# Conditional row loading for the expert loop: the first load into the transposed-input buffer, the unit predicate, and initialising the narrow row buffer

A Trainium2 kernel in Tile, reviewed for correctness before it was run.

## The reference

~~~python
import numpy as np
import jax
import jax.numpy as jnp
def _softmax(x, axis=-1):
    return jax.nn.softmax(x, axis=axis)
def _gelu(x):
    return jax.nn.gelu(x, approximate=True)
def _silu(x):
    return jax.nn.silu(x)
def _sigmoid(x):
    return jax.nn.sigmoid(x)
def _layernorm(x, axis=-1, eps=1e-05):
    m = jnp.mean(x, axis=axis, keepdims=True)
    v = jnp.var(x, axis=axis, keepdims=True)
    return (x - m) / jnp.sqrt(v + eps)
def _scatter_add(tgt, idx, src, axis=0):
    return tgt.at[idx].add(src)
def _segment_sum(src, seg, n):
    return jax.ops.segment_sum(src, seg, n)
kernel_name = 'mk_gnn_ffn_d1_gnn_r16_0338d9'
def setup_inputs(seed: int=0):
    np.random.seed(seed)
    _w = jnp.asarray
    def _rec_inputs():
        import jax
        import jax.numpy as jnp
        _gk = jax.random.key(seed)
        x = -0.000364 + 1 * jax.random.normal(jax.random.fold_in(_gk, 1), (625, 768), jnp.float32)
        src = jax.random.randint(jax.random.fold_in(_gk, 2), (20000,), 0, 625, jnp.int32)
        dst = jax.random.randint(jax.random.fold_in(_gk, 3), (20000,), 0, 625, jnp.int32)
        _o = jnp.argsort(dst, stable=True)
        src = src[_o]
        dst = dst[_o]
        return (x, src, dst)
    x, src, dst = _rec_inputs()
    def _L0_gnn_setup():
        import jax, jax.numpy as jnp
        import numpy as np
        N_NODES = 1250
        N_EDGES = 10000
        IN_DIM = 768
        HID = 256
        HEADS = 4
        OUT_DIM = 768
        LN_EPS = 1e-05
        def _add_self_loops(edge_index, n):
            loop = jnp.arange(n, dtype=edge_index.dtype)
            return jnp.concatenate([edge_index, jnp.stack([loop, loop])], axis=1)
        def gat_conv(x, edge_index, W, a_src, a_dst, bias, heads, out_ch, concat):
            n = x.shape[0]
            ei = _add_self_loops(edge_index, n)
            src, dst = (ei[0], ei[1])
            xl = (x @ W).reshape(n, heads, out_ch)
            alpha_src = jnp.einsum('nhc,hc->nh', xl, a_src)
            alpha_dst = jnp.einsum('nhc,hc->nh', xl, a_dst)
            e = jax.nn.leaky_relu(alpha_src[src] + alpha_dst[dst], 0.2)
            m = jax.ops.segment_max(e, dst, num_segments=n)
            e = jnp.exp(e - m[dst])
            s = jax.ops.segment_sum(e, dst, num_segments=n)
            alpha = e / (s[dst] + 1e-16)
            msg = xl[src] * alpha[:, :, None]
            out = jax.ops.segment_sum(msg, dst, num_segments=n)
            out = out.reshape(n, heads * out_ch) if concat else out.mean(axis=1)
            return out + bias
        def layer_norm(x, g, b):
            mu = jnp.mean(x, axis=-1, keepdims=True)
            var = jnp.var(x, axis=-1, keepdims=True)
            return (x - mu) * jax.lax.rsqrt(var + LN_EPS) * g + b
        key = jax.random.key(seed)
        ks = jax.random.split(key, 16)
        s = 0.02
        HC = HID * HEADS
        return {'x': jax.random.normal(ks[0], (N_NODES, IN_DIM), jnp.float32), 'edge_index': jax.random.randint(ks[1], (2, N_EDGES), 0, N_NODES, jnp.int64 if jax.config.jax_enable_x64 else jnp.int32), 'W1': jax.random.normal(ks[2], (IN_DIM, HC), jnp.float32) * s, 'a_src1': jax.random.normal(ks[3], (HEADS, HID), jnp.float32) * s, 'a_dst1': jax.random.normal(ks[4], (HEADS, HID), jnp.float32) * s, 'b1': jnp.zeros((HC,), jnp.float32), 'g1': jnp.ones((HC,), jnp.float32), 'be1': jnp.zeros((HC,), jnp.float32), 'Wr1': jax.random.normal(ks[5], (IN_DIM, HC), jnp.float32) * s, 'br1': jnp.zeros((HC,), jnp.float32), 'W2': jax.random.normal(ks[6], (HC, OUT_DIM), jnp.float32) * s, 'a_src2': jax.random.normal(ks[7], (1, OUT_DIM), jnp.float32) * s, 'a_dst2': jax.random.normal(ks[8], (1, OUT_DIM), jnp.float32) * s, 'b2': jnp.zeros((OUT_DIM,), jnp.float32), 'g2': jnp.ones((OUT_DIM,), jnp.float32), 'be2': jnp.zeros((OUT_DIM,), jnp.float32), 'Wr2': jax.random.normal(ks[9], (HC, OUT_DIM), jnp.float32) * s, 'br2': jnp.zeros((OUT_DIM,), jnp.float32)}
    _L0_gnn_all = _L0_gnn_setup()
    _L0_gnn_in = {k: v for k, v in _L0_gnn_all.items() if k in ('W1', 'a_src1', 'a_dst1', 'b1', 'g1', 'be1', 'Wr1', 'br1', 'W2', 'a_src2', 'a_dst2', 'b2', 'g2', 'be2', 'Wr2', 'br2')}
    del _L0_gnn_all
    def _L0_ffn_setup():
        import jax, jax.numpy as jnp
        import numpy as np
        B, T, D = (2, 1024, 768)
        H, HS = (12, 64)
        E, K = (8, 1)
        DF = 4 * D
        EPS = 1e-05
        def _ln(x, g, b):
            mu = jnp.mean(x, axis=-1, keepdims=True)
            var = jnp.mean(jnp.square(x - mu), axis=-1, keepdims=True)
            return (x - mu) * jax.lax.rsqrt(var + EPS) * g + b
        key = jax.random.key(seed)
        ks = jax.random.split(key, 12)
        s = 0.02
        return {'x': jax.random.normal(ks[0], (B, T, D), dtype=jnp.float32), 'ln1_g': jnp.ones((D,), jnp.float32), 'ln1_b': jnp.zeros((D,), jnp.float32), 'ln2_g': jnp.ones((D,), jnp.float32), 'ln2_b': jnp.zeros((D,), jnp.float32), 'Wq': jax.random.normal(ks[1], (H, D, HS), jnp.float32) * s, 'Wk': jax.random.normal(ks[2], (H, D, HS), jnp.float32) * s, 'Wv': jax.random.normal(ks[3], (H, D, HS), jnp.float32) * s, 'Wp': jax.random.normal(ks[4], (D, D), jnp.float32) * s, 'bp': jnp.zeros((D,), jnp.float32), 'Wg': jax.random.normal(ks[5], (D, E), jnp.float32) * s, 'W1': jax.random.normal(ks[6], (E, D, DF), jnp.float32) * s, 'b1': jnp.zeros((E, DF), jnp.float32), 'W2': jax.random.normal(ks[7], (E, DF, D), jnp.float32) * s, 'b2': jnp.zeros((E, D), jnp.float32)}
    _L0_ffn_all = _L0_ffn_setup()
    _L0_ffn_in = {k: v for k, v in _L0_ffn_all.items() if k in ('ln1_g', 'ln1_b', 'ln2_g', 'ln2_b', 'Wq', 'Wk', 'Wv', 'Wp', 'bp', 'Wg', 'W1', 'b1', 'W2', 'b2')}
    del _L0_ffn_all
    return {'x': x, 'src': src, 'dst': dst, 'L0_gnn_W1': _L0_gnn_in['W1'], 'L0_gnn_a_src1': _L0_gnn_in['a_src1'], 'L0_gnn_a_dst1': _L0_gnn_in['a_dst1'], 'L0_gnn_b1': _L0_gnn_in['b1'], 'L0_gnn_g1': _L0_gnn_in['g1'], 'L0_gnn_be1': _L0_gnn_in['be1'], 'L0_gnn_Wr1': _L0_gnn_in['Wr1'], 'L0_gnn_br1': _L0_gnn_in['br1'], 'L0_gnn_W2': _L0_gnn_in['W2'], 'L0_gnn_a_src2': _L0_gnn_in['a_src2'], 'L0_gnn_a_dst2': _L0_gnn_in['a_dst2'], 'L0_gnn_b2': _L0_gnn_in['b2'], 'L0_gnn_g2': _L0_gnn_in['g2'], 'L0_gnn_be2': _L0_gnn_in['be2'], 'L0_gnn_Wr2': _L0_gnn_in['Wr2'], 'L0_gnn_br2': _L0_gnn_in['br2'], 'L0_ffn_ln1_g': _L0_ffn_in['ln1_g'], 'L0_ffn_ln1_b': _L0_ffn_in['ln1_b'], 'L0_ffn_ln2_g': _L0_ffn_in['ln2_g'], 'L0_ffn_ln2_b': _L0_ffn_in['ln2_b'], 'L0_ffn_Wq': _L0_ffn_in['Wq'], 'L0_ffn_Wk': _L0_ffn_in['Wk'], 'L0_ffn_Wv': _L0_ffn_in['Wv'], 'L0_ffn_Wp': _L0_ffn_in['Wp'], 'L0_ffn_bp': _L0_ffn_in['bp'], 'L0_ffn_Wg': _L0_ffn_in['Wg'], 'L0_ffn_W1': _L0_ffn_in['W1'], 'L0_ffn_b1': _L0_ffn_in['b1'], 'L0_ffn_W2': _L0_ffn_in['W2'], 'L0_ffn_b2': _L0_ffn_in['b2']}
def reference(x, src, dst, L0_gnn_W1, L0_gnn_a_src1, L0_gnn_a_dst1, L0_gnn_b1, L0_gnn_g1, L0_gnn_be1, L0_gnn_Wr1, L0_gnn_br1, L0_gnn_W2, L0_gnn_a_src2, L0_gnn_a_dst2, L0_gnn_b2, L0_gnn_g2, L0_gnn_be2, L0_gnn_Wr2, L0_gnn_br2, L0_ffn_ln1_g, L0_ffn_ln1_b, L0_ffn_ln2_g, L0_ffn_ln2_b, L0_ffn_Wq, L0_ffn_Wk, L0_ffn_Wv, L0_ffn_Wp, L0_ffn_bp, L0_ffn_Wg, L0_ffn_W1, L0_ffn_b1, L0_ffn_W2, L0_ffn_b2):
    import jax
    import jax.numpy as jnp
    def _L0_gnn_ref(x, edge_index, W1, a_src1, a_dst1, b1, g1, be1, Wr1, br1, W2, a_src2, a_dst2, b2, g2, be2, Wr2, br2):
        import jax, jax.numpy as jnp
        import numpy as np
        N_NODES = 1250
        N_EDGES = 10000
        IN_DIM = 768
        HID = 256
        HEADS = 4
        OUT_DIM = 768
        LN_EPS = 1e-05
        def _add_self_loops(edge_index, n):
            loop = jnp.arange(n, dtype=edge_index.dtype)
            return jnp.concatenate([edge_index, jnp.stack([loop, loop])], axis=1)
        def gat_conv(x, edge_index, W, a_src, a_dst, bias, heads, out_ch, concat):
            n = x.shape[0]
            ei = _add_self_loops(edge_index, n)
            src, dst = (ei[0], ei[1])
            xl = (x @ W).reshape(n, heads, out_ch)
            alpha_src = jnp.einsum('nhc,hc->nh', xl, a_src)
            alpha_dst = jnp.einsum('nhc,hc->nh', xl, a_dst)
            e = jax.nn.leaky_relu(alpha_src[src] + alpha_dst[dst], 0.2)
            m = jax.ops.segment_max(e, dst, num_segments=n)
            e = jnp.exp(e - m[dst])
            s = jax.ops.segment_sum(e, dst, num_segments=n)
            alpha = e / (s[dst] + 1e-16)
            msg = xl[src] * alpha[:, :, None]
            out = jax.ops.segment_sum(msg, dst, num_segments=n)
            out = out.reshape(n, heads * out_ch) if concat else out.mean(axis=1)
            return out + bias
        def layer_norm(x, g, b):
            mu = jnp.mean(x, axis=-1, keepdims=True)
            var = jnp.var(x, axis=-1, keepdims=True)
            return (x - mu) * jax.lax.rsqrt(var + LN_EPS) * g + b
        h0 = x
        h = gat_conv(x, edge_index, W1, a_src1, a_dst1, b1, HEADS, HID, True)
        h = layer_norm(h, g1, be1)
        h = jax.nn.relu(h)
        h = h + (h0 @ Wr1 + br1)
        h1 = h
        h = gat_conv(h, edge_index, W2, a_src2, a_dst2, b2, 1, OUT_DIM, False)
        h = layer_norm(h, g2, be2)
        h = h + (h1 @ Wr2 + br2)
        return h
    def _L0_ffn_ref(x, ln1_g, ln1_b, ln2_g, ln2_b, Wq, Wk, Wv, Wp, bp, Wg, W1, b1, W2, b2):
        import jax, jax.numpy as jnp
        import numpy as np
        B, T, D = (2, 1024, 768)
        H, HS = (12, 64)
        E, K = (8, 1)
        DF = 4 * D
        EPS = 1e-05
        def _ln(x, g, b):
            mu = jnp.mean(x, axis=-1, keepdims=True)
            var = jnp.mean(jnp.square(x - mu), axis=-1, keepdims=True)
            return (x - mu) * jax.lax.rsqrt(var + EPS) * g + b
        b, t, d = x.shape
        h = _ln(x, ln1_g, ln1_b)
        q = jnp.einsum('btd,hds->bhts', h, Wq)
        k = jnp.einsum('btd,hds->bhts', h, Wk)
        v = jnp.einsum('btd,hds->bhts', h, Wv)
        scores = jnp.einsum('bhts,bhus->bhtu', q, k) * d ** (-0.5)
        causal = jnp.tril(jnp.ones((t, t), dtype=bool))
        scores = jnp.where(causal, scores, -jnp.inf)
        att = jax.nn.softmax(scores, axis=-1)
        out = jnp.einsum('bhtu,bhus->bhts', att, v)
        out = out.transpose(0, 2, 1, 3).reshape(b, t, d)
        x = x + out @ Wp + bp
        h2 = _ln(x, ln2_g, ln2_b).reshape(-1, d)
        gate_logits = h2 @ Wg
        w, sel = jax.lax.top_k(gate_logits, K)
        w = jax.nn.softmax(w.astype(jnp.float32), axis=-1).astype(x.dtype)
        n = h2.shape[0]
        combine = jnp.zeros((n, Wg.shape[1]), x.dtype).at[jnp.arange(n)[:, None], sel].add(w)
        hid = jax.nn.relu(jnp.einsum('nd,edf->enf', h2, W1) + b1[:, None, :])
        y = jnp.einsum('enf,efd->end', hid, W2) + b2[:, None, :]
        moe = jnp.einsum('ne,end->nd', combine, y)
        return x + moe.reshape(b, t, d)
    edge_index = jnp.stack([src, dst])
    x = x + _L0_gnn_ref(_layernorm(x, axis=-1), edge_index, L0_gnn_W1, L0_gnn_a_src1, L0_gnn_a_dst1, L0_gnn_b1, L0_gnn_g1, L0_gnn_be1, L0_gnn_Wr1, L0_gnn_br1, L0_gnn_W2, L0_gnn_a_src2, L0_gnn_a_dst2, L0_gnn_b2, L0_gnn_g2, L0_gnn_be2, L0_gnn_Wr2, L0_gnn_br2)
    x = x + _L0_ffn_ref(_layernorm(x, axis=-1)[None], L0_ffn_ln1_g, L0_ffn_ln1_b, L0_ffn_ln2_g, L0_ffn_ln2_b, L0_ffn_Wq, L0_ffn_Wk, L0_ffn_Wv, L0_ffn_Wp, L0_ffn_bp, L0_ffn_Wg, L0_ffn_W1, L0_ffn_b1, L0_ffn_W2, L0_ffn_b2)[0]
    return x
_drawn_inputs = setup_inputs
def setup_inputs(seed=0):
    import zlib
    import numpy as np
    out = dict(_drawn_inputs(seed))
    spreads = {'L0_gnn_b1': (0.0, 0.1),
     'L0_gnn_g1': (1.0, 0.2),
     'L0_gnn_be1': (0.0, 0.1),
     'L0_gnn_br1': (0.0, 0.1),
     'L0_gnn_b2': (0.0, 0.1),
     'L0_gnn_g2': (1.0, 0.2),
     'L0_gnn_be2': (0.0, 0.1),
     'L0_gnn_br2': (0.0, 0.1),
     'L0_ffn_ln1_g': (1.0, 0.2),
     'L0_ffn_ln1_b': (0.0, 0.1),
     'L0_ffn_ln2_g': (1.0, 0.2),
     'L0_ffn_ln2_b': (0.0, 0.1),
     'L0_ffn_bp': (0.0, 0.1),
     'L0_ffn_b1': (0.0, 0.269),
     'L0_ffn_b2': (0.0, 0.1)}
    factors = {'L0_ffn_Wq': 8.0, 'L0_ffn_Wk': 8.0, 'L0_gnn_a_dst2': 3.244}
    for name, (base, spread) in spreads.items():
        noise = np.random.default_rng([zlib.crc32(name.encode()), seed]).standard_normal(out[name].shape)
        drawn = base * np.exp(spread * noise) if base else spread * noise
        out[name] = jnp.asarray(drawn.astype(out[name].dtype))
    for name, factor in factors.items():
        out[name] = (out[name] * factor).astype(out[name].dtype)
    return out
~~~

## The kernel before

This version read memory that it had not written, or went out of bounds:

~~~text
RuntimeError: Attempt to read data for sbuf tensor xid_71 (id: 6) accessed memory that's partially uninitialized
~~~

Parts that the change does not touch are left out, as marked.

~~~python
from contextlib import ExitStack, nullcontext
import concourse.bass as bass
import concourse.tile as tile
from concourse import mybir
from concourse.bass import ds
from concourse.masks import make_identity
from concourse._compat import with_exitstack
F32 = mybir.dt.float32
F16 = mybir.dt.float16
BF16 = mybir.dt.bfloat16
I32 = mybir.dt.int32
U32 = mybir.dt.uint32
AF = mybir.ActivationFunctionType
OP = mybir.AluOpType
AX = mybir.AxisListType
PSUM = bass.MemoryType.PSUM
DRAM = bass.MemoryType.DRAM
N = 625
R = 125
T = N // R
XR = 120
D = 768
KD = D // 128
HC = 1024
KH = HC // 128
HEADS, HID = 4, 256
NE = 20000
EJ = NE // R
GJ = 4
G = EJ // GJ
GE = R * GJ
MAXIN = GE - 1
SH = (N + 1) // 2
FIELD = 4096.0
PART = 16
ROUND = 12582912.0
H, HS = 12, 64
E, DF = 8, 3072
B = 128
NS = E + N // B
SHUFFLE = (0, 3, 2, 4, 1, 5, 6, 7)
Q = 32
U = B // Q + 1
TA = 3
RE = 640
NR = E * RE + 2 * B
FC = 1024
NFC = DF // FC
NK = DF // 128
BH = E * NK // 2
BLK = FC // 128
NEG = -1.0e30
EPS = 1e-5
ORDER = mybir.DependencyInfo(mybir.DependencyClass.Sync, mybir.DependencyReason.DATA)
# ... lines 55 to 57 left out
def gnn_moe_kernel(ctx: ExitStack, tc: tile.TileContext, p, out):
    nc = tc.nc
    const = ctx.enter_context(tc.tile_pool(name="const", bufs=1))
    keep = ctx.enter_context(tc.tile_pool(name="keep", bufs=1))
    small = ctx.enter_context(tc.tile_pool(name="small", bufs=4))
    dram = ctx.enter_context(tc.tile_pool(name="dram", bufs=1, space=DRAM))
    early = ctx.enter_context(ExitStack())
    wp = early.enter_context(tc.tile_pool(name="wp", bufs=4))
    xg = dram.tile([NR, D], F32, name="xg")
    xr = dram.tile([NR, D + 1], F32, name="xr")
    xid_all = keep.tile([128, T, D + 1], F32, name="xid")
    xid = xid_all[:R]
    x = xid[:, :, :D]
    bT_all = keep.tile([128, E * NK], F32, name="bT_all")
    nc.gpsimd.iota(xid.bitcast(I32)[:, :, D:D + 1].rearrange("p t o -> p (t o)"),
                   pattern=[[R, T]], base=0, channel_multiplier=1)
    def wload(name, k, n, src):
        w = wp.tile([128, 3072], F32, tag="w", name=name)
# ... lines 76 to 85 left out
    ident = const.tile([128, 128], F32, name="ident")
    make_identity(nc, ident)
    eps = const.tile([128, 1], F32, name="eps")
    nc.vector.memset(eps, EPS)
    eps2 = const.tile([128, 1], F32, name="eps2")
    nc.vector.memset(eps2, EPS * EPS)
    nc.scalar.activation(small.tile([R, 1], F32, name="sd"), eps[:R], AF.Sqrt)
    before32 = const.tile([R, R], F32, name="before32")
# ... lines 94 to 96 left out
    before = const.tile([R, R], BF16, name="before")
    nc.vector.tensor_copy(before, before32)
    ones = const.tile([R, R], BF16, name="ones")
    nc.vector.memset(ones, 1.0)
    idr = ident[:R, :R]
    def norm_stats(a, n):
        st = small.tile([R, 2, 6], F32, name="st")
        for i in range(2):
            nc.vector.bn_stats(st[:, i, :], a[:, i * (n // 2):(i + 1) * (n // 2)])
        mv = small.tile([R, 2], F32, name="mv")
        nc.vector.bn_aggr(mv, st.rearrange("p a b -> p (a b)"))
        sd = small.tile([R, 1], F32, name="sd")
        nc.scalar.activation(sd, mv[:, 1:2], AF.Sqrt, bias=eps[:R])
        rs = small.tile([R, 1], F32, name="rstd")
# ... lines 111 to 121 left out
    with tc.tile_pool(name="gnn", bufs=1) as gp:
        C = gp.tile([R, T, N], F32, name="C")
        yT = gp.tile([128, T * D], F32, tag="yT", name="yT")[:, :KD * N]
        yT = yT.rearrange("p (k n) -> p k n", k=KD)
        xl = gp.tile([R, T, HC], F32, tag="xl", name="xl1")
        rows = gp.tile([R, HEADS, N], F32, tag="rows", name="rows1")
        al = gp.tile([R, 2, T, HEADS], F32, tag="al", name="al1")
        def load_bc(tag, v, n, eng=nc.gpsimd):
            b = gp.tile([B, D if tag == "bc4" else HC], F32, tag=tag, name=tag)
            eng.dma_start(b[:, :n], row_bcast(v, n))
            return b[:R, :n]
        def residual(t):
            pr = gp.tile([R, HC], F32, name="pr", bufs=3)
# ... lines 135 to 140 left out
        def lifted(rows, al, t, h):
            z = gp.tile([R, N], F32, name="z", bufs=4)
            nc.scalar.activation(z, rows[:, h, :], AF.Identity, bias=al[:, 1, t, h:h + 1])
            nc.vector.scalar_tensor_tensor(z, z, 0.2, z, op0=OP.mult, op1=OP.max)
            return z
        with tc.tile_pool(name="oneh", bufs=12) as op_, \
                tc.tile_pool(name="cps", bufs=1, space=PSUM) as cps_, \
                tc.tile_pool(name="pps", bufs=3, space=PSUM) as pps:
            bb = []
            flat = op_.tile([2 * G, GE + MAXIN], F32, name="flat", bufs=1)
# ... lines 151 to 168 left out
            for i in range(2):
                bb.append(op_.tile([BH, 128], F32, name=f"bb{i}", bufs=1))
                nc.gpsimd.dma_start(bb[i], p["L0_ffn_b1"].rearrange("e (k p) -> (e k) p", p=128)
                                    [i * BH:(i + 1) * BH, :])
            def etile(shape, name, dtype=F32):
                return op_.tile([R] + shape, dtype, name=name, bufs=1)
# ... lines 175 to 179 left out
            cps = cps_.tile([R, T, 512], F32, name="cps")
# ... lines 181 to 184 left out
            def step(at, on_act):
                o = op_.tile([R, SH + 1], F16, name="step")
                if on_act:
                    nc.scalar.activation(o, iota[:, :SH + 1], AF.Sign, bias=at, scale=-1.0)
                else:
                    nc.vector.tensor_scalar(o, iota[:, :SH + 1], at, 2.0, op0=OP.is_lt, op1=OP.mult)
                return o
            made = []
            def target(n, at, weight):
                o = op_.tile([R, n], F16, name=f"oh{n}", bufs=12 if n == R else 2)
                with tc.issue_after(made[0].ins) if made else nullcontext():
                    m = nc.vector.tensor_scalar(o, iota[:, :n], at, weight, op0=OP.is_equal,
                                                op1=OP.mult)
# ... lines 198 to 218 left out
            pt = pps.tile([128, 512], F32, tag="p1", name="pt")
# ... lines 220 to 226 left out
            pt0 = pps.tile([128, 512], F32, tag="p1", name="pt0")
# ... lines 228 to 233 left out
            tli = op_.tile([1, G], I32, name="tli", bufs=1)
# ... lines 235 to 241 left out
            def overlaps():
                cnt = etile([T - 1], "cntg")
                for t in range(1, T):
                    below = op_.tile([R, G], F32, name="below", bufs=2)
# ... lines 246 to 253 left out
                for i, a in enumerate((past, upper, dst)):
                    r = etile([T - 1, GJ], f"rest{i}")
                    for t in range(T - 1):
                        m = op_.tile([R, GJ, G], F32, name="m_", bufs=2)
# ... lines 258 to 264 left out
            oki = op_.tile([1, 1], I32, name="oki", bufs=1)
            def examine():
                nc.vector.tensor_copy(flat[:G, GE:], ahead)
                bad = op_.tile([G, 2], F32, name="bad", bufs=1)
                for i, (d, op) in enumerate(((1, OP.is_gt), (MAXIN, OP.is_equal))):
                    m = op_.tile([G, GE], F32, name="wrong", bufs=1)
# ... lines 271 to 273 left out
                one32 = op_.tile([G, 1], F32, name="one32", bufs=1)
                nc.vector.memset(one32, 1.0)
                ptot = pps.tile([128, 512], F32, tag="p1", name="ptot")
# ... lines 277 to 280 left out
            def units():
                for t in range(T):
                    y = y0 if t == 0 else norm(t, made[-1])
                    for k in range(0, KD, 3):
                        tp = pps.tile([128, 4, 128], F32, tag="p1", name="tpy")
# ... lines 286 to 290 left out
                    for i in range(2):
                        pp = pps.tile([128, 512], F32, tag="p1", name="pp1")
# ... lines 293 to 297 left out
                    for h in range(HEADS):
                        c = slice(h * HID, (h + 1) * HID)
                        for k, b in enumerate((bs, bd)):
                            junk = op_.tile([R, HID], F32, name="junk", bufs=2)
# ... lines 302 to 305 left out
                    tp = pps.tile([128, 4, 128], F32, tag="p1", name="tpa1")
                    for h in range(HEADS):
                        nc.tensor.transpose(tp[:R, h, :R],
                                            al[:, 0, t, h:h + 1].to_broadcast([R, R]), idr)
                    nc.scalar.copy(rows[:, :, cols(t)], tp[:R, :, :R])
                yield
                for i in range(2):
                    pp = pps.tile([128, 512], F32, tag="p1", name="ppr")
# ... lines 314 to 316 left out
            def expert_biases():
                tb = pps.tile([128, 512], F32, tag="p1", name="tb")
# ... lines 319 to 321 left out
            def norm(t, after):
                with tc.issue_after(after.ins):
                    mu, rs = norm_stats(x[:, t, :], D)
                y = op_.tile([R, D], F32, name="y", bufs=2)
# ... lines 326 to 355 left out
            def decode(t, acc=False):
                d = op_.tile([R, SH], F32, name="d", bufs=2)
                nc.scalar.copy(d, cps[:, t, 1:SH + 1])
                nc.vector.tensor_tensor(d, cps[:, t, :SH], d, op=OP.subtract)
                hi = op_.tile([R, SH], F32, name="hi", bufs=2)
                nc.vector.tensor_scalar(hi, d, 1.0 / FIELD, ROUND, op0=OP.mult, op1=OP.add)
                if acc:
# ... lines 363 to 365 left out
                    nc.vector.tensor_add(C[:, t, SH:], C[:, t, SH:], hi[:, :last])
                else:
                    nc.scalar.activation(C[:, t, SH:], hi[:, :last], AF.Identity, bias=unround)
                    nc.vector.scalar_tensor_tensor(C[:, t, :last], C[:, t, SH:], -FIELD, d[:, :last],
                                                   op0=OP.mult, op1=OP.add)
                    nc.vector.tensor_copy(C[:, t, last:SH], d[:, last:])
            for t in range(T):
                decode(t)
            zs = [lifted(rows, al, 0, h) for h in range(HEADS)]
            ok = nc.values_load(oki[0:1, 0:1], min_val=0, max_val=1)
            made.clear()
# ... lines 377 to 392 left out
        sx = right.enter_context(tc.tile_pool(name="sx", bufs=1, side="right", reuse_waits="tile"))
        l1g = load_vector(sx.tile([B, D], F32, tag="xa", name="l1g"), p["L0_ffn_ln1_g"])
        l1b = load_vector(sx.tile([B, D + 1], F32, tag="ra", name="l1b")[:, :D], p["L0_ffn_ln1_b"])
        norms = keep.tile([R, T, 4], F32, name="norms")
        with tc.tile_pool(name="gw", bufs=2, reuse_waits="tile") as gw, \
                tc.tile_pool(name="gps", bufs=2, space=PSUM, reuse_waits="tile") as ps, \
                tc.tile_pool(name="hps", bufs=2, space=PSUM, reuse_waits="tile") as hps:
            def psum_half():
                return hps.tile([128, 512], F32, name="ph")
            def turn(dst, src, k, t):
                tp = ps.tile([128, 8, 128], F32, tag="p2", name="tp")
# ... lines 404 to 406 left out
            class Messages:
                def __init__(self, t, heads):
                    self.t, self.heads = t, heads
                    self.neg = gw.tile([R, N], F32, name="neg", bufs=1)
                    nc.vector.tensor_scalar(self.neg, C[:, t, :], 0.0, NEG, op0=OP.is_equal,
                                            op1=OP.mult)
                    self.tot = small.tile([R, HEADS], F32, name="tot")
                    self.z, self.zT, self.agg = {}, {}, None
                def weigh(self, h, rows, al, z=None):
                    z = z if z is not None else lifted(rows, al, self.t, h)
                    m = small.tile([R, 2], F32, name="m")
                    nc.vector.tensor_tensor_reduce(z, z, self.neg, scale=1.0, scalar=-3.0e38,
# ... lines 419 to 425 left out
                def turn(self, h):
                    tp = ps.tile([128, 8, 128], F32, tag="p2", name="tpz")
# ... lines 428 to 430 left out
                    self.zT[h] = gw.tile([R, T, R], F32, name="zT")
                    nc.scalar.copy(self.zT[h], tp[:R, :T, :R])
                def gather(self, h, pieces, xl, tag="acc"):
                    if self.agg is None:
                        self.agg = ps.tile([128, 8, 128] if tag == "p2" else [128, 1024], F32,
                                           tag=tag, name="agg", bufs=1 if tag == "acc" else 2)
                        if tag == "p2":
                            self.agg = self.agg.rearrange("p a b -> p (a b)")
# ... lines 439 to 443 left out
                def inverse(self):
                    inv = small.tile([R, HEADS], F32, name="inv")
# ... lines 446 to 456 left out
            h1T = gw.tile([128, KH, N], F32, name="h1T", bufs=1)
            msgs = {0: Messages(0, HEADS)}
            for h in range(HEADS):
                msgs[0].weigh(h, rows, al, zs[h])
            def project_residual(t):
                res[t] = residual(t)
# ... lines 463 to 466 left out
            def messages(t, between=None):
# ... lines 468 to 470 left out
                for h in range(HEADS):
                    this.turn(h)
                    if then:
                        then.weigh(h, rows, al)
                    if h:
                        this.gather(h - 1, [((h - 1) * HID, (h - 1) * HID, HID)], xl)
                if between is not None:
                    turn(h1T, between, KH, t - 1)
                h = HEADS - 1
                this.gather(h, [(h * HID, h * HID, HID)], xl)
                inv = this.inverse()
                hw = gw.tile([R, HC], F32, tag="hw", name="hw1")
# ... lines 483 to 489 left out
            def project(t):
# ... lines 491 to 496 left out
                for s, b in enumerate((as2, ad2)):
                    junk = gw.tile([R, HC], F32, tag="hw", name="junk")
# ... lines 499 to 509 left out
            xl2 = gp.tile([128, T * D], F32, tag="yT", name="xl2")[:R]
            xl2 = xl2.rearrange("p (t d) -> p t d", t=T)
            al2 = gp.tile([R, 2, T, HEADS], F32, name="al2")
# ... lines 513 to 517 left out
            nc.scalar.activation(small.tile([R, 1], F32, name="sd"), eps[:R], AF.Exp)
# ... lines 519 to 533 left out
            rows2 = gp.tile([R, HEADS, N], F32, tag="rows", name="rows2")
            tp = ps.tile([128, 8, 128], F32, tag="p2", name="tpa")
# ... lines 536 to 541 left out
            def finish2(t):
                m = msgs.pop(t)
                inv = m.inverse()
                hw = gw.tile([R, HC], F32, tag="hw", name="hw2")
# ... lines 546 to 551 left out
            def messages2(t):
                if t + 1 < T:
                    msgs[t + 1].turn(0)
                if t + 3 < T:
                    weigh2(t + 3)
                msgs[t].gather(0, [(0, 0, 384), (512, 384, 384)], xl2, "p2" if t % 2 else "acc")
                with tc.issue_after(msgs[t].weighed.ins):
                    nc.vector.tensor_add(x[:, t, :], x[:, t, :], br2)
# ... lines 560 to 574 left out
    pos = [keep.tile([R, 1], I32, name=f"pos{t}") for t in range(T)]
    nblk = keep.tile([1, 1], I32, name="nblk")
    table = keep.tile([1, 2, NS + 1], I32, name="table")
    first = keep.tile([1, 1], I32, name="first")
    sxt = right.enter_context(tc.tile_pool(name="sxt", bufs=1, side="right", reuse_waits="tile"))
    xaT = sxt.tile([128, KD, B], F32, name="xaT")
    pool, SP, PE = mybir.EngineType.Pool, mybir.EngineType.SP, mybir.EngineType.PE
    rt = ctx.enter_context(ExitStack())
    ap = rt.enter_context(tc.tile_pool(name="rt", bufs=1, side="right", reuse_waits="tile"))
    with tc.tile_pool(name="att", bufs=1, reuse_waits="tile") as a1, \
            tc.tile_pool(name="aw", bufs=3, reuse_waits="tile") as aw, \
            tc.tile_pool(name="aps", bufs=2, space=PSUM, reuse_waits="tile") as ps:
        bp, l2g, l2b = (load_vector(ap.tile([B, D], F32, tag=n, name=n), p["L0_ffn_" + m])
                        for n, m in (("bp", "bp"), ("l2g", "ln2_g"), ("l2b", "ln2_b")))
        wg = ap.tile([128, KD, E], F32, name="wg")
        nc.gpsimd.dma_start(wg, p["L0_ffn_Wg"].rearrange("(k p) e -> p k e", p=128))
        zt = ap.tile([B, D + 1], F32, tag="zt", name="zt")
        nc.vector.memset(zt[:, :D], 0.0)
        nc.gpsimd.iota(zt.bitcast(I32)[:, D:D + 1], pattern=[[0, 1]], base=N, channel_multiplier=0)
        def head_weights(name, w, which=(0, 1)):
            got = []
            for i in which:
                t_ = wp.tile([128, 3072], F32, tag="w", name=f"{name}{i}")
# ... lines 598 to 604 left out
        def turn(dst, src, k, t):
            for a in range(0, k, 3):
                tp = ps.tile([128, 512], F32, tag="tp", name="tp")
# ... lines 608 to 612 left out
        xx = ap.tile([R, T, D], F32, name="xx")
        hT = ap.tile([128, KD, N], F32, tag="xT", name="hT")
# ... lines 615 to 618 left out
        def first_norm(t):
            st = small.tile([R, 2, 6], F32, name="st1")
# ... lines 621 to 627 left out
            hw = aw.tile([R, D], F32, tag="eT0" if t % 2 else "e", name="h", bufs=1)
# ... lines 629 to 632 left out
        for t in range(T):
            with tc.high_priority() if t < T - 1 else nullcontext():
                hw = first_norm(t)
            turn(hT, hw, KD, t)
        xa = sx.tile([B, D], F32, tag="xa", name="xa")
        ra = sx.tile([B, D + 1], F32, tag="ra", name="ra")
        later = a1.tile([R, N], F32, name="later")
# ... lines 640 to 642 left out
        v = a1.tile([R, T, D], F32, name="v")
        w = head_weights("L0_ffn_Wv", p["L0_ffn_Wv"])
        for t in range(T):
            for i in range(2):
                pp = ps.tile([128, 512], F32, tag="p1", name="pv")
                for c in range(KD):
                    nc.tensor.matmul(pp[:R, :384], hT[:, c, cols(t)], w[i][:, c, :],
                                     start=(c == 0), stop=(c == KD - 1))
                done = (nc.scalar.copy if i else nc.vector.tensor_copy)(
                    v[:, t, i * 384:(i + 1) * 384], pp[:R, :384])
        wq, wk = [], []
# ... lines 654 to 660 left out
        for i in range(2):
            wpj.append(a1.tile([128, KD, 384], F32, name=f"wpj{i}"))
# ... lines 663 to 665 left out
        for buf, w in ((xg, D), (xr, D + 1)):
            v_ = buf.rearrange("(p b) d -> p b d", b=nb)
            for b in range(0, nb, 8):
                n = min(8, nb - b)
                s = nc.sync.dma_start(v_[:, b:b + n, :], zt[:, None, :w].to_broadcast([B, n, w]))
                tc.add_manual_dep(s.ins, v_done.ins.name, ORDER)
        h2 = ap.tile([R, T, D], F32, tag="xT", name="h2")
        lg = ap.tile([R, T, E], F32, name="lg")
        aT = a1.tile([128, KD, N], F32, tag="aT", name="aT")
        qk = {}
        def queries_keys(j):
            i, c0 = j // 3, (j % 3) * 128
            qk[j] = [aw.tile([128, N], F32, name=n, bufs=2) for n in ("qT", "kT")]
            for dst, w, scale in ((qk[j][0], wq[i], D ** -0.5), (qk[j][1], wk[i], 1.0)):
                for a, b in ((0, SH), (SH, N)):
                    pp = ps.tile([128, 512], F32, tag="p1", name="pq")
# ... lines 682 to 696 left out
        def weigh(j, part, apart=False):
            at, bank = places(part), places(part, 512)
            qT, kT = qk[j]
            sc = [ps.tile([128, 1024], F32, tag="sc", name="sc")[:R] for h in range(2)]
# ... lines 701 to 708 left out
            e = aw.tile([R, 2, 8 * R], F32, tag="e", name="e", bufs=1)
            of = aw.tile([R, 3, T, 2], F32, name="of")
# ... lines 711 to 718 left out
            for t in part:
# ... lines 720 to 727 left out
                if not apart:
                    done = divide(t)
            return divide if apart else done
        def turn_probs(j, part, tag, both=False):
            e, at = weights.pop((j, part)), places(part)
            blocks = [(t, h, u) for t in part for h in range(2) for u in range(t + 1)]
            eT = aw.tile([128, len(blocks), R], F32, tag=f"eT{tag}", name="eT", bufs=1)[:R]
            for k in range(0, len(blocks), 4):
                tp = ps.tile([128, 512], F32, tag="p1" if both and k >= 8 else "tp", name="tpe")
                some = blocks[k:k + 4]
                for i, (t, h, u) in enumerate(some):
                    nc.tensor.transpose(tp[:R, i * R:(i + 1) * R],
                                        e[:, h, at[t]][:, cols(u)], idr)
                (nc.scalar.copy if k % 8 else nc.vector.tensor_copy)(
                    eT[:, k:k + len(some), :],
                    tp[:R, :len(some) * R].rearrange("p (u t) -> p u t", t=R))
            for k, b in enumerate(blocks):
                turned[(j,) + b] = eT[:, k, :]
        def mix(j, tiles, tag="p1"):
            for some in tiles:
                o = ps.tile([128, 512], F32, tag=tag, name="o")
                t0 = min(some)
                for t in some:
                    for u in range(t + 1):
                        for h in range(2):
                            c = (2 * j + h) * HS
                            nc.tensor.matmul(o[h * HS:(h + 1) * HS, (t - t0) * R:(t - t0 + 1) * R],
                                             v[:, u, c:c + HS], turned.pop((j, t, h, u)),
                                             start=(u == 0), stop=(u == t))
                (nc.scalar.copy if len(some) > 1 else nc.vector.tensor_copy)(
                    aT[:, j, t0 * R:(t0 + len(some)) * R], o[:, :len(some) * R])
        def tile_turned(src, dst):
            for k in range(0, KD, 3):
                tp = ps.tile([128, 512], F32, tag="tp", name="tp")
# ... lines 762 to 766 left out
        def turn_rows(dst, src, ps, part, copy):
            k0, k1 = ((0, 4), (4, KD))[part]
            tp = ps.tile([128, 512], F32, tag="tp", name="tpx").rearrange("p (k r) -> p k r", k=4)
# ... lines 770 to 774 left out
        def project(t, i, cs):
            if cs[0] == 0:
                po[t, i] = ps.tile([128, 512], F32, tag="p1", name="po")
# ... lines 778 to 780 left out
            if cs[-1] == KD - 1:
                xv = xx[:, t, i * 384:(i + 1) * 384]
                nc.vector.tensor_add(xv, xv, po.pop((t, i))[:R, :384])
                if i == 0:
                    stats[t] = small.tile([R, 2, 6], F32, name="st")
                nc.vector.bn_stats(stats[t][:, i, :], xv)
                if i == 1:
                    mv = small.tile([R, 2], F32, name="mv")
                    nc.vector.bn_aggr(mv, stats[t].rearrange("p a b -> p (a b)"))
                    sd = small.tile([R, 1], F32, name="sd")
                    nc.scalar.activation(sd, mv[:, 1:2], AF.Sqrt, bias=eps[:R])
                    stats[t] = mv, sd
        def second_norm(t):
# ... lines 794 to 797 left out
            rs = small.tile([R, 1], F32, name="rstd")
# ... lines 799 to 801 left out
        def gate_turn(t):
            h2T = ap.tile([B, D + 1], F32, tag="zt", name="h2T")
            h2T = h2T[:, :KD * R].rearrange("p (k t) -> p k t", k=KD)
            h2Ts[t] = tile_turned(h2[:, t, :], h2T)
        def gate(t):
            h2T = h2Ts.pop(t)
            pl = ps.tile([128, 512], F32, tag="tp", name="pl")
# ... lines 809 to 813 left out
        ef = ap.tile([R, T], F32, name="ef")
        ei = ap.tile([R, T], I32, name="ei")
        oh = ap.tile([R, T, E], BF16, name="oh")
        io8 = ap.tile([R, E], F32, name="io8")
        nc.gpsimd.iota(io8, pattern=[[1, E]], base=0, channel_multiplier=0,
                       allow_small_or_imprecise_dtypes=True)
        origin = ap.tile([R, 1], F32, name="origin")
        def best(a):
            mx = small.tile([R, 8], F32, name="mx")
            nc.vector.max(mx, a)
            mi = small.tile([R, 8], U32, name="mi")
# ... lines 825 to 830 left out
        def choose_first():
            pc = ps.tile([128, 512], F32, tag="tp", name="pc")
            nc.tensor.matmul(pc[:R, :E], ones, oh[:, 0, :], start=True, stop=True)
            c0 = small.tile([R, E], F32, name="c0")
# ... lines 835 to 838 left out
        def scatter(buf, src, t):
# ... lines 840 to 842 left out
            for q in scatters.setdefault(id(buf), []):
                tc.declare_no_dep(s.ins, q.ins, reason="other rows")
            scatters[id(buf)].append(s)
        def send(t):
            pk = ps.tile([128, 512], F32, tag="tp", name="pk")
            for s in range(t + 1):
                nc.tensor.matmul(pk[:R, :E], before if s == t else ones, oh[:, s, :],
                                 start=(s == 0), stop=(s == t))
            rank = small.tile([R, E], F32, name="rank")
            slot = small.tile([R, 1], F32, name="slot")
# ... lines 853 to 945 left out
    def piece(ew, l, c):
        (w2 if l else w1)[c] = ew.tile([128, FC // 128, D] if l else [128, KD, FC], F32,
                                       name=f"ew{l}_{c}")
    def load_half(to, e, c, k, **cond):
        return nc.sync.dma_start(to, W1[ds(e, 1), :, c * FC:(c + 1) * FC]
                                 .rearrange("o (p k) f -> p (o k) f", p=128)[:, k:k + 3], **cond)
    def load_piece(e, l, c, **cond):
        if l:
            of_e = W2[ds(e, 1), c * FC:(c + 1) * FC, :].rearrange(
                "o (k two p) d -> two p (o k) d", two=2, p=128)
            to = w2[c].rearrange("p (k two) d -> two p k d", two=2)
            return [nc.sync.dma_start(to[i], of_e[i], **cond) for i in range(2)]
        return [load_half(w1[c][:, k:k + 3, :], e, c, k, **cond) for k in range(0, KD, 3)]
    ewa = ctx.enter_context(tc.tile_pool(name="ewa", bufs=1, reuse_waits="tile"))
    mw = ctx.enter_context(tc.tile_pool(name="mw", bufs=2, reuse_waits="tile"))
    sp = ctx.enter_context(tc.tile_pool(name="sps", bufs=2, space=PSUM, reuse_waits="tile"))
    routing = ctx.enter_context(ExitStack())
    ps = routing.enter_context(tc.tile_pool(name="rps", bufs=1, space=PSUM, reuse_waits="tile"))
# ... lines 964 to 967 left out
    hb = [mw.tile([128, 512], F32, name=f"hb{i}", bufs=1) for i in range(2)]
    hT = [mw.tile([128, 4, 128], F32, name=f"hT{c}", bufs=1) for c in range(2 * NFC)]
    pw = [sp.tile([128, 512], F32, name=f"pw{i}", bufs=1) for i in range(2)]
    rw = mw.tile([B, D + 1], F32, name="rw", bufs=1)
    iw, iq = (mw.tile([B, 1], I32, name=n, bufs=1) for n in ("iw", "iq"))
    def biases(e):
        bT = mw.tile([128, NK], F32, name="bT")
        of_e = bT_all.rearrange("p (e k) -> p e k", k=NK)[:, ds(e, 1), :]
        return bT, nc.vector.tensor_copy(bT, of_e.rearrange("p o k -> p (o k)"))
    def load_first(e, new):
        with tc.manual_schedule(engines={SP}):
            for c in range(NFC):
                load_piece(e, 0, c, cond=new)
    def load_second(e, new):
        with tc.manual_schedule(engines={SP}):
            for c in range(NFC):
                load_piece(e, 1, c, cond=new)
    class Wide:
        def __init__(self, M, xT, bT):
            self.M, self.xT, self.bT = M, xT, bT
            self.P = P = B // M
            self.C = 512 if P == 1 else FC // P
            self.n = DF // (self.C * P)
            self.K = self.C // 128
        def block(self, c, g, k):
            return 2 * k + c % 2 if self.P == 1 else g * self.K + k
        def into(self, c):
            M, P, C = self.M, self.P, self.C
            ph = sp.tile([128, 512], F32, name="ph")
            if P == 1:
                w = w1[c // 2].rearrange("p k (j two f) -> p k two j f", two=2, f=128)[:, :, None, c % 2]
            else:
                w = w1[c].rearrange("p k (g j f) -> p k g j f", g=P, f=128)
            for k in range(KD):
# ... lines 1002 to 1007 left out
        def turn(self, c):
            M = self.M
            tp = sp.tile([128, 4, 128], F32, tag="tp", name="tph")
            for k in range(self.K):
                nc.tensor.transpose(tp[:, k, :], hb[c % 2][:, k * 128:(k + 1) * 128], ident)
            for k in range(self.K):
                for g in range(self.P):
                    f = self.block(c, g, k) + (c // 2 if self.P == 1 else c) * BLK
                    r = slice(g * M, (g + 1) * M)
                    self.made = nc.scalar.activation(hT[c][:, k, r], tp[:, k, r], AF.Relu,
                                                     bias=self.bT[:, f:f + 1])
        def out_of(self, c):
            M, P, K, n = self.M, self.P, self.K, self.n
            w = w2[c // 2 if P == 1 else c]
            order = [(k, i) for k in sorted(range(K), key=lambda k: self.block(c, 0, k) % 2)
                     for i in range(2)]
            for k, i in sorted(order, key=lambda o: o[1]) if c == n - 1 else order:
                for g in range(P):
                    mm = nc.tensor.matmul(
# ... lines 1027 to 1037 left out
        def end(self):
# ... lines 1039 to 1044 left out
            return mm
    def prepare(rows, idx, M):
        nc.vector.tensor_copy(idx[:M], rows.bitcast(I32)[:M, D:D + 1])
    def add_up(rows, py, M):
        P = B // M
        yv = rows[:M, :D].rearrange("p (i c) -> p i c", i=2)
        w = 384 * min(P, 4) // 4
        for i in range(2):
            for g in range(P):
                for cc in range(4 // P):
                    cs = slice(cc * w, (cc + 1) * w)
                    nc.vector.tensor_add(yv[:, i, cs], yv[:, i, cs], py[i][g * M:(g + 1) * M, cs])
    def scatter_out(rows, idx, M):
        return nc.gpsimd.indirect_dma_start(
            out=out, out_offset=bass.IndirectOffsetOnAxis(ap=idx[:M], axis=0),
            in_=rows[:M, :D], in_offset=None, bounds_check=N - 1, oob_is_err=False)
    def first_step(xT, bT, rows):
        wide = Wide(B, xT, bT)
        with tc.manual_schedule(engines={PE}):
# ... lines 1064 to 1081 left out
        with tc.issue_after(wide.copied.ins):
            turn_next()
            prepare(rows, iw, B)
        add_up(rows, pw, B)
        scatter_out(rows, iw, B)
        yield wide.made
    first_a = nc.values_load(first[0:1, 0:1], engines=[mybir.EngineType.DVE], min_val=0, max_val=E - 1)
# ... lines 1089 to 1105 left out
    pc = ps.tile([128, 512], F32, tag="p1", name="cnt")
# ... lines 1107 to 1110 left out
    def row8(name, *shape, tag=None):
        return ap.tile([1, *shape], F32, name=name, tag=tag or name)
# ... lines 1113 to 1177 left out
    who = row8("who", NS)
    v.tensor_reduce(who, sel, AX.X, OP.add)
    real = row8("real", NS)
    v.tensor_scalar(real, who, float(E), None, op0=OP.is_lt)
    v.tensor_scalar_min(who, who, float(E - 1))
    v.tensor_tensor(sel, ioe, who[:, :, None].to_broadcast([1, NS, E]), op=OP.is_equal)
    its = row8("its", 5, NS)
    for i, a in enumerate((base, n_first, odd, number, done)):
        m = row8(f"its{i}", NS, E, tag="itsof")
        v.tensor_mul(m, sel, a[:, None, :].to_broadcast([1, NS, E]))
        v.tensor_reduce(its[:, i, :], m, AX.X, OP.add)
    begin, n_first, odd, its_number, from_row = (its[:, i, :] for i in range(5))
    loc = row8("loc", 3, NS)
    at, u, w_ = (loc[:, i, :] for i in range(3))
    v.tensor_sub(at, ios[:, :, 0], begin)
    v.scalar_tensor_tensor(u, who, 0.0, real, op0=OP.is_gt, op1=OP.mult)
    v.scalar_tensor_tensor(tabf[:, 1, :NS], at, 0.0, u, op0=OP.is_equal, op1=OP.mult)
    v.scalar_tensor_tensor(u, at, 0.0, n_first, op0=OP.is_equal, op1=OP.mult)
    v.scalar_tensor_tensor(tabf[:, 2, :NS], u, 4.0, real, op0=OP.add, op1=OP.mult)
    v.scalar_tensor_tensor(u, at, 4.0, n_first, op0=OP.mult, op1=OP.add)
    v.scalar_tensor_tensor(u, at, 0.0, u, op0=OP.is_gt, op1=OP.mult)
    v.scalar_tensor_tensor(w_, at, 0.0, odd, op0=OP.is_equal, op1=OP.mult)
    v.tensor_add(u, u, w_)
    v.scalar_tensor_tensor(at, u, float(Q), from_row, op0=OP.mult, op1=OP.add)
    v.tensor_scalar(tabf[:, 3, :NS], at, float(NR - U * Q), None, op0=OP.min)
    a = tabf[:, 0, :]
    v.scalar_tensor_tensor(a[:, :NS], its_number, 2.0, tabf[:, 1, :NS], op0=OP.mult, op1=OP.add)
    w = tabf[:, 2, :NS]
    v.scalar_tensor_tensor(w, a[:, 1:], 8.0, w, op0=OP.mult, op1=OP.add)
    v.scalar_tensor_tensor(w, a[:, :NS], 128.0, w, op0=OP.mult, op1=OP.add)
    v.tensor_copy(table, tabf[:, 2:, :])
    rt.close()
    ewb = ctx.enter_context(tc.tile_pool(name="ewb", bufs=1, reuse_waits="tile"))
    loads = []
    for l, c in ((0, 1), (1, 1), (0, 2), (1, 2)):
        piece(ewb, l, c)
        loads += load_piece(first_e, l, c)
    first_load = loads[-1]
    def behind(s, first):
        tc.add_manual_dep(s.ins, first.ins.name, ORDER)
    free = xid_all.rearrange("p t d -> p (t d)")
    xb = free[:, :U * Q * KD].rearrange("p (b c) -> p b c", b=U)
    xT = free[:, U * Q * KD:2 * U * Q * KD].rearrange("p (k r) -> p k r", k=KD)
    def rows_in(row, w):
        rows = xg[ds(row, U * Q), :].rearrange("(b r) (q c) -> b q r c", r=Q, q=4)
        for b in range(U):
            nc.scalar.dma_start(xb[:, b, :], rows[b], cond=unit(w, b))
    def unit(w, b):
        return (w >> (b + 1) // 2) & 1
    def turn_next():
        return nc.vector.transpose(xT.rearrange("p j (b r) -> p b j r", r=Q),
                                   xb.rearrange("p b (r j) -> p b j r", r=Q))
    def word(i, *engines):
        return nc.values_load(table[0:1, 0, ds(i, 1)], min_val=0, max_val=2047,
                              **(dict(engines=engines) if engines else {}))
    def row_of(i, engine):
        return nc.values_load(table[0:1, 1, ds(i, 1)], engines=[engine], min_val=0,
                              max_val=NR - U * Q)
    ACT = mybir.EngineType.Activation
    rows_in(row_of(0, ACT), word(0, ACT))
    first_made, = step_a
    right.close()
    routing.close()
    sp2 = ctx.enter_context(tc.tile_pool(name="sp2", bufs=1, space=PSUM, reuse_waits="tile"))
    pq = [sp2.tile([128, 512], F32, name=f"pq{i}") for i in range(2)]
    mq = ctx.enter_context(tc.tile_pool(name="mq", bufs=1, reuse_waits="tile"))
    rq = mq.tile([2 * Q, D + 1], F32, name="rq")
    nc.vector.memset(rq[Q:, :], 0.0)
    idle = mq.tile([1, 8], F32, name="idle")
    rs = mq.tile([2 * Q, 2, 384], F32, name="rs")
    hq = mq.tile([128, NK, Q], F32, name="hq")
    def narrow(bT, *then):
        def into(c):
            ph = sp.tile([128, 4, 128], F32, tag="tp", name="phq").rearrange("p a b -> p (a b)")[:, :BLK * Q]
            w = w1[c].rearrange("p k (j g r) -> p k j g r", g=4, r=Q)
            v = ph.rearrange("p (j r) -> p j r", r=Q)
            for k in range(KD):
                for g in range(4):
                    nc.tensor.matmul(v[g * Q:(g + 1) * Q], xT[:, k, :Q], w[:, k, :, g],
                                     start=(k == 0), stop=(k == KD - 1))
            turned = nc.vector.transpose(hq[:, c * BLK:(c + 1) * BLK], v)
            for j in range(c * BLK, (c + 1) * BLK):
                nc.scalar.activation(hq[:, j, :], hq[:, j, :], AF.Relu, bias=bT[:, j:j + 1])
            return turned
        with tc.manual_schedule(engines={PE}):
            for c in range(NFC):
                turned = into(c)
        load_first(*then)
        with tc.manual_schedule(engines={PE}):
            order = [(c, j, i) for c in range(NFC) for j in range(0, BLK, 4) for i in range(2)]
            for c, j, i in sorted(order, key=lambda o: o[0] and 1 + o[2]):
                for g in range(4):
                    nc.tensor.matmul(
                        pq[i][g * Q:(g + 1) * Q, :384], hq[:, c * BLK + j + g, :],
                        w2[c][:, j + g, i * 384:(i + 1) * 384], start=(c == 0 and j == 0),
                        stop=(c == NFC - 1 and j == BLK - 4))
        with tc.issue_after(turned.ins):
            prepare(rq, iq, Q)
        yq = rq[:, :D].rearrange("p (i c) -> p i c", i=2)
        for i in range(2):
            nc.vector.tensor_add(rs[:, i, :], yq[:, i, :], pq[i][:2 * Q, :384])
            nc.vector.tensor_add(rs[:, i, :], rs[:, i, :], pq[i][2 * Q:, :384])
            nc.vector.tensor_add(yq[:Q, i, :], rs[:Q, i, :], rs[Q:, i, :])
    word_0 = word(0, SP)
    load_first((word_0 >> 8) & 7, (word_0 >> 7) & 1)
    load_second((word_0 >> 8) & 7, (word_0 >> 7) & 1)
    n_blk = nc.values_load(nblk[0:1, 0:1], min_val=1, max_val=NS)
    sp_order.close()
    with tc.For_i(0, n_blk, 1, iteration_sync="reg_based") as i:
        w = word(i)
        then = (w >> 4) & 7, (w >> 3) & 1
        rows_in(row_of(i + 1, ACT), word(i + 1, ACT))
        row = row_of(i, pool)
        for b in (1, 3):
            s = nc.gpsimd.dma_start(rw[(b - 1) * Q:(b + 1) * Q], xr[ds(row + b * Q, 2 * Q), :],
                                    cond=unit(w, b))
            behind(s, loads[b - 1])
        nc.gpsimd.dma_start(rq[:Q], xr[ds(row, Q), :], cond=unit(w, 0))
        bT, s = biases((w >> 8) & 7)
        behind(s, first_load)
# ... lines 1298 to 1311 left out
        def scatter_narrow(*others):
            s = scatter_out(rq, iq, Q)
            for o in others:
                tc.declare_no_dep(s.ins, o.ins, reason="other rows")
            behind(s, first_load)
        def finish(M):
# ... lines 1318 to 1334 left out
_INS = [
# ... lines 1336 to 1341 left out
def kernel(**inputs):
# ... lines 1343 to 1349 left out
    for name in _INS:
        a = _np.ascontiguousarray(inputs[name])
        arrays[f"in_{name}_dram"] = a
        args[name] = nc.dram_tensor(f"in_{name}_dram", a.shape, _mybir.dt.from_np(a.dtype),
                                    kind="ExternalInput").ap()
    out = nc.dram_tensor("out_0_dram", (N, D), F32, kind="ExternalOutput").ap()
# ... lines 1356 to 1360 left out
~~~

## The change

Each expert step can use up to five 32-row units: one for the narrow path and four for the wide path. Only the units that a step uses are fetched, and the low three bits of the step's table word select them. The first fetch is made unconditional, so that the block buffer carved from `xid_all` is completely written before it is transposed. The unit predicate treats those low bits as a unit count, and the narrow row buffer is zeroed as a whole before the loop.

~~~diff
--- before.py
+++ after.py
@@ -1217,14 +1217,15 @@
         tc.add_manual_dep(s.ins, first.ins.name, ORDER)
     free = xid_all.rearrange("p t d -> p (t d)")
     xb = free[:, :U * Q * KD].rearrange("p (b c) -> p b c", b=U)
     xT = free[:, U * Q * KD:2 * U * Q * KD].rearrange("p (k r) -> p k r", k=KD)
-    def rows_in(row, w):
+    def rows_in(row, w=None):
         rows = xg[ds(row, U * Q), :].rearrange("(b r) (q c) -> b q r c", r=Q, q=4)
         for b in range(U):
-            nc.scalar.dma_start(xb[:, b, :], rows[b], cond=unit(w, b))
+            cond = {} if w is None else dict(cond=unit(w, b))
+            nc.scalar.dma_start(xb[:, b, :], rows[b], **cond)
     def unit(w, b):
-        return (w >> (b + 1) // 2) & 1
+        return (w if b == 0 else (w + 2) >> 2 if b < 3 else w >> 2) & 1
     def turn_next():
         return nc.vector.transpose(xT.rearrange("p j (b r) -> p b j r", r=Q),
                                    xb.rearrange("p b (r j) -> p b j r", r=Q))
     def word(i, *engines):
@@ -1233,17 +1234,17 @@
     def row_of(i, engine):
         return nc.values_load(table[0:1, 1, ds(i, 1)], engines=[engine], min_val=0,
                               max_val=NR - U * Q)
     ACT = mybir.EngineType.Activation
-    rows_in(row_of(0, ACT), word(0, ACT))
+    rows_in(row_of(0, ACT))
     first_made, = step_a
     right.close()
     routing.close()
     sp2 = ctx.enter_context(tc.tile_pool(name="sp2", bufs=1, space=PSUM, reuse_waits="tile"))
     pq = [sp2.tile([128, 512], F32, name=f"pq{i}") for i in range(2)]
     mq = ctx.enter_context(tc.tile_pool(name="mq", bufs=1, reuse_waits="tile"))
     rq = mq.tile([2 * Q, D + 1], F32, name="rq")
-    nc.vector.memset(rq[Q:, :], 0.0)
+    nc.vector.memset(rq, 0.0)
     idle = mq.tile([1, 8], F32, name="idle")
     rs = mq.tile([2 * Q, 2, 384], F32, name="rs")
     hq = mq.tile([128, NK, Q], F32, name="hq")
     def narrow(bT, *then):
~~~

## The check

The check is the build for the chip, then a run in the instruction-level simulator with its race detector on. The run must end, and the outputs must be finite and agree with the reference within bounds. The ways it can end:

A. it passes
B. a data race: two accesses to the same memory (SBUF, PSUM or DRAM) that nothing orders, a PSUM bank conflict among them
C. a semaphore race: a wait that different increments can meet, or an increment or clear that is not ordered with a wait and can change what the wait sees
D. deadlock or hang: instructions wait on each other for ever, whether the build finds the cycle, the simulator stops, or the run times out
E. NaN or inf turns up in an output or on the way
F. wrong values: finite, but they differ from the reference by more than the check allows
G. a read of memory that was never written or still holds another tile's data, or an access out of bounds
H. the build refuses the kernel: no space, an operand or instruction that the hardware rules do not allow, or a check of the builder such as low-precision accumulation
I. the chip stops the program with an error

## The review, before the run

**The old read error.** `xid_all` has 128 partitions, but the visible writes to its rows go through `xid_all[:R]`, with R = 125. `turn_next` reads all of `xb`: 5·32·6 = 960 columns on 128 partitions. Any block skipped by its condition left partitions 125 to 127 unwritten.

`rows_in(row_of(0, ACT))` now issues five DMAs without `cond`. Each moves `rows[b]`, 4×32 rows of 192 elements, into `xb[:, b, :]`, [128, 192]. Together they write all 960 columns. The call precedes `first_made, = step_a`, which resumes the generator and runs the first `turn_next()`. Later skipped blocks leave old finite rows.

**Source rows.** `xg` has 8·640 + 256 = 5376 = 42·128 rows, all zero-filled from `zt` before the scatters. The start row is capped at NR − 160 = 5216, so an unconditional fetch of 160 rows stays inside. The DRAM tile's dependencies order the fetch after fill and scatters, as before.

**The predicate.** The low bits are `(u + 4) * real`, where u is `n_first` at the expert's first step and 0 afterwards. Later rows start at `4*at + n_first`, so the first step holds 4 + n_first units and the field is a count n. U = 5 bounds n at 5.
- b = 0 is fetched for odd n.
- b = 1, 2 test bit 2 of n + 2, which is set for n = 2, 3, 4, 5.
- b = 3, 4 test bit 2 of n, which is set for n = 4, 5.

So n = 1 gives narrow only. n = 2 and 3 give a 64-row wide step, and n = 4 and 5 a 128-row one, with the narrow unit added when n is odd. The old shifts fetched only b = 3, 4 of the wide units for n = 4. The carry of `w + 2` could matter only for n = 6 or 7. The word itself stays within 15·128 + 15·8 + 7 = 2047, which matches `max_val`.

**Wide rows.** `rw[0:64]` uses `unit(w, 1)` and `rw[64:128]` uses `unit(w, 3)`. A 64-row step reads only the first half and a 128-row step reads both, provided the omitted branches test the same count. `rw` has no visible memset, so a mismatch there would be another unwritten read, unless an earlier step had loaded that half.

**Narrow rows.** `rq` is [64, 769]. The memset now covers all of it. The loop's DMA to `rq[:Q]` overlaps the memset, and Tile tracks that write-after-write. The upper half stays zero because only `yq[:Q]` is rewritten. A zero index in `rq[:Q]` would scatter to row 0, but only if `narrow` ran on an even count without its load.

**Reuse in flight.** The loop's `rows_in(row_of(i + 1, ACT), word(i + 1, ACT))` overwrites `xb` after the previous `turn_next` read it. Both use the same tile, so Tile orders them. Loop and semaphore structure is unchanged.

**Table end.** i + 1 reaches at most NS = 12, and the table has 13 entries. The whole-row `v.tensor_copy(table, tabf[:, 2:, :])` precedes the failing transpose, so an unwritten last column would already have been reported.

**Transpose.** The Trainium skill's VectorE page says that engine transposes independent 32×32 blocks. The views are built for that: q selects the partition quadrant and r the row in the block. Stale units land in `xT` columns that the selected step does not consume.

**Space and build.** No tile grows and no PSUM changes. The predicate adds one addition to an already accepted shift-and-mask expression.

**Least trusted place.** The omitted branch conditions in the loop body deserve the least trust. They must read the low bits as a count, and they first run after the point where the old version stopped. The table arithmetic and U = 5 support that reading.

Chances: A 71%, B 6%, C 2%, D 3%, E 1%, F 7%, G 7%, H 2%, I 1%.

Forecast: A

## The result

The version passed the check.

## Why

Two runs decide the main point. The version before stopped with "Attempt to read data for sbuf tensor xid_71 (id: 6) accessed memory that's partially uninitialized", and the version after passed. The edits went in together, so their effects are not measured separately.

**The first fill.** `xid = xid_all[:R]` with R = 125 leaves partitions 125 to 127 of `xid_all` outside every visible early write. `xb` is cut from `xid_all`, and `turn_next` reads its five blocks of 192 columns on all 128 partitions. `rows_in(row_of(0, ACT))` now issues five DMAs without a condition, which together write all 960 columns. The call stands before `first_made, = step_a`, which resumes the generator containing `turn_next()`. Both touch one tile, so Tile orders the transpose after the loads.

Under the old shifts, block 0 needed bit 0, blocks 1 and 2 bit 1, and blocks 3 and 4 bit 2. Only a field of 7 filled every block. The new predicate fills all five only for n = 5. Keeping the first load conditional, even with the new predicate, would leave block 0 unfetched for n = 4. That version was not run.

**The predicate.** `tabf[:, 2, :NS]` receives `(u + 4.0) * real`, an amount rather than a mask. The new expression fetches block 0 for odd n, blocks 1 and 2 for n = 2 to 5, and blocks 3 and 4 for n = 4 and 5. Leaving out the `+ 2` would drop blocks 1 and 2 for n = 2 and 3. A wide step would then work on stale columns of `xT`, and `rw[0:64]` would not be loaded. This was not run either.

**Source bounds.** `OP.min` with `float(NR - U * Q)` caps the start row at 5216. An unconditional 160 rows therefore end no later than row 5376, which is NR. The zero fill writes `xg` before this point, so unused rows are finite.

**The narrow buffer.** `nc.vector.memset(rq, 0.0)` covers all 64 rows. The conditional load of `rq[:Q]` writes over part of it later, and Tile orders that overlap. The upper half stays zero, because the visible later writes, that load and the add into `yq[:Q]`, stay in the first 32 rows. Had the memset moved inside the loop after the load, it would have erased the fetched rows and their ids; not run.

**Later trips.** `rows_in(row_of(i + 1, ACT), word(i + 1, ACT))` may skip blocks. After the complete first fill, a skipped block holds older finite rows. A pass with the race detector on agrees with the reuse of `xb` being ordered.

**Not settled.** The tool message names the tensor and not the reading instruction, so the transpose as the reader is an inference. The definition of `n_first` and the loop's branch conditions are left out, so the code shown does not settle the range of n or the match between loads and steps; the passing run supports them for the counts that its input produced. The runs do not show which counts n occurred, nor whether zeroing `rq[:Q]` was needed.

## On a chip

In `narrow`, `nc.vector.tensor_add(yq[:Q, i, :], rs[:Q, i, :], rs[Q:, i, :])` reads two SBUF inputs that start at partitions 0 and 32. The Trainium skill's VectorE page says such an instruction can hang together with a later Vector instruction that nothing holds back, and that the compiler back end refuses a `tensor_tensor` whose SBUF inputs start at different partitions. Tile makes the later Vector instructions that can hang with it wait; whether that back end was part of the check's build is not shown, nor whether the simulator models the hang, and no chip run is shown.

## The review in hindsight

The forecast was right. The step that decided it was to count what the five unconditional DMAs write, "all 960 columns" on 128 partitions, and to place that call before the generator's `turn_next()`. Working the predicate through for n = 1 to 5 then lowered the risk of wrong values.

Two steps were weaker than they sounded. "U = 5 bounds n at 5" takes a buffer size as proof of a value range; the bound comes from `n_first`, whose definition is left out. The phrase "precedes the failing transpose" treats the transpose as the known reader, while the message names only the tensor. The argument about the table's last column leans on that inference. Naming the loop's branches as the least trusted place was fair, since the first error gave no evidence about code that runs after it.

## What to carry to other kernels

When a buffer is loaded under conditions but read whole, list for every value of the condition which parts get written, make the first fill complete on all partitions that the reader covers, and check that no step uses a part that it did not fetch. When a field drives several predicates, settle from the line that writes it whether it is a count or a bit mask, and tabulate each predicate over the values that can occur. When a conditional load becomes unconditional, check again that its source range stays inside the tensor and has been written.
